# A change to a kernel

A Trainium2 kernel in raw Bass. Each change is traced through the code before it is run; then its result is given, and at the end why.

## The inputs

From the reference program:

~~~python
kernel_name = 'mk_prb_d1_jaxref_r8_69f707'
~~~

The reference program's inputs, by name, type and shape:

~~~text
L0_attn_x: float32 [16, 256, 128]
L0_attn_W: float32 [128, 128]
L0_attn_b: float32 [128]
L0_ffn_gate_w: float32 [8, 128]
L0_ffn_expert_bias: float32 [8]
L0_ffn_w_up: float32 [8, 176, 128]
L0_ffn_w_down: float32 [8, 128, 176]
L0_ffn_shared_w_up: float32 [176, 128]
L0_ffn_shared_w_down: float32 [128, 176]
~~~

## The kernel

This version passes the check below. Parts that the changes do not touch are left out, as marked.

~~~python
from contextlib import ExitStack
import concourse.bass as bass
from concourse import mybir
ALU = mybir.AluOpType
ACT = mybir.ActivationFunctionType
F32 = mybir.dt.float32
BF16 = mybir.dt.bfloat16
I32 = mybir.dt.int32
U32 = mybir.dt.uint32
P = 128
D = 128
S = 256
E = 8
HID = 176
TAIL = HID - P
NH = E * HID
KT = NH // P
Q = 2
TILES = 4
CH = TILES * P
LN_EPS = 1e-5
ATT_EPS = 1e-7
W_AT, REST_AT, B_AT, EB_AT, EARLY = 0, D, D + 64, D + 65, D + 65 + E
SUP_AT, SDOWN_AT, STAIL_AT, LATE = 0, P, P + D, P + D + D
def moe_attention_kernel(nc, x, early, late, up, down, out):
    NCH = x.shape[0]
    with ExitStack() as ctx:
        def sb(name, shape, dt=F32):
            return ctx.enter_context(nc.sbuf_tensor(name, shape, dt))
        def ps(name, shape, dt=F32):
            return ctx.enter_context(nc.psum_tensor(name, shape, dt))
        def sem(name):
            return ctx.enter_context(nc.semaphore(name))
# ... lines 34 to 48 left out
        inv_dist = sb("inv_dist", [P, 2 * P])
        decay = sb("decay", [P, 4 * P])
        minus_half = sb("minus_half", [P, TILES])
        eps = sb("eps", [P, 1])
        std = sb("std", [P, TILES])
        unused = sb("unused", [P, 2])
        x_sb = sb("x_sb", [P, NCH, TILES, D])
        stats = sb("stats", [P, 2, TILES, 6])
        meanvar = sb("meanvar", [P, 2, TILES, 2])
        var_eps = sb("var_eps", [P, TILES])
        neg_mean = sb("neg_mean", [P, 2, TILES])
        rstd = sb("rstd", [P, 2, TILES])
        xn = sb("xn", [P, NCH, TILES, D + 2])
        xnT = sb("xnT", [P, 4, CH])
        xnTb = sb("xnTb", [P, 4, CH], BF16)
        projT = sb("projT", [P, 2, CH])
        weighted = sb("weighted", [P, 2, Q, 2 * S])
        probs = sb("probs", [P, 2, Q, 2 * S])
        rowsum = sb("rowsum", [P, Q, 2])
        rownorm = sb("rownorm", [P, Q, 2])
        scaled = sb("scaled", [P, 2, 2, D])
        resid = sb("resid", [P, 2, TILES, D])
        final = sb("final", [P, NCH, TILES, D])
        gate_sign = sb("gate_sign", [P, 1])
        expneg = sb("expneg", [P, S])
        onep = sb("onep", [P, TILES, E])
        scores = sb("scores", [P, TILES, E])
        biased = sb("biased", [P, TILES, 2 * E])
        top8 = sb("top8", [P, TILES, E])
        pair = sb("pair", [P, TILES, E])
        marked = sb("marked", [P, TILES, 2 * E])
# ... lines 80 to 83 left out
        hiddenT = sb("hiddenT", [P, 2, TILES, KT, P], BF16)
        srelu = sb("srelu", [P, 2, CH])
        shidden = sb("shidden", [P, 2, CH])
        rest_relu = sb("rest_relu", [P, 2, S])
        rest_hidden = sb("rest_hidden", [P, 4, S])
        h_ps = ps("h_ps", [P, 3 * CH])
        dots_ps = ps("dots", [P, CH])
        small = ps("small", [P, CH])
        side = ps("side", [P, CH])
        out_ps = ps("out_ps", [P, 2 * CH])
        x_loaded = [sem(f"x_loaded{c}") for c in range(NCH)]
        x_first = [sem(f"x_first{h}") for h in range(2)]
        eps_set, std_made, first_rstd = sem("eps_set"), sem("std_made"), sem("first_rstd")
        decay_turned, decay_copied = sem("decay_turned"), sem("decay_copied")
        early_loaded, late_loaded = sem("early_loaded"), sem("late_loaded")
        up_cast, down_cast = sem("up_cast"), sem("down_cast")
        ident_step, ident_made = sem("ident_step"), sem("ident_made")
        iotas_made, ones_set, halves_set = sem("iotas_made"), sem("ones_set"), sem("halves_set")
        fillers_set, decay_step, inverse_made, decay_made = (
            sem("fillers_set"), sem("decay_step"), sem("inverse_made"), sem("decay_made"))
        stats_step, stats_ready, rstd_step, rstd_ready, xn_ready = (
            sem("stats_step"), sem("stats_ready"), sem("rstd_step"), sem("rstd_ready"), sem("xn_ready"))
        first_xn_ready, fourth_xn_ready = sem("first_xn_ready"), sem("fourth_xn_ready")
        first_half_made, first_half_taken = sem("first_half_made"), sem("first_half_taken")
        xT_made, xT_taken, xTb_ready = sem("xT_made"), sem("xT_taken"), sem("xTb_ready")
        top_found, pair_set, marks_set, hot_step = sem("top_found"), sem("pair_set"), sem("marks_set"), sem("hot_step")
        sign_step, sign_set = sem("sign_step"), sem("sign_set")
        rest_made, logits_taken, rest_taken, rest_squared = (
            sem("rest_made"), sem("logits_taken"), sem("rest_taken"), sem("rest_squared"))
        expT_made, expT_taken = sem("expT_made"), sem("expT_taken")
        proj_made, proj_taken = sem("proj_made"), sem("proj_taken")
        dots_made, dots_taken = sem("dots_made"), sem("dots_taken")
        tanh_done, exp_done, masked = sem("tanh_done"), sem("exp_done"), sem("masked")
        attn_made, attn_step, attn_taken = sem("attn_made"), sem("attn_step"), sem("attn_taken")
        attn_scaled, first_resid = sem("attn_scaled"), sem("first_resid")
        pool_squared = sem("pool_squared")
        second_scaled, second_resid = sem("second_scaled"), sem("second_resid")
        topk_step, gates_ready = sem("topk_step"), sem("gates_ready")
        h_made, h_taken, squared = sem("h_made"), sem("h_taken"), sem("squared")
        half_made, half_taken, half_squared = sem("half_made"), sem("half_taken"), sem("half_squared")
        ident_narrowed, turned, turned_taken = (
            sem("ident_narrowed"), sem("turned"), [sem(f"turned_taken{part}") for part in range(3)])
        hT_loaded = [[sem(f"hT_loaded{par}{t}") for t in range(TILES)] for par in range(2)]
        first_proj_made, first_proj_taken = sem("first_proj_made"), sem("first_proj_taken")
        second_xn_ready = sem("second_xn_ready")
        sup_made, sup_taken, sup_squared = sem("sup_made"), sem("sup_taken"), sem("sup_squared")
        out_made, sdown_made, final_ready, stored = sem("out_made"), sem("sdown_made"), sem("final_ready"), sem("stored")
        WARM = 10
        HALF = NH // 2
        PARTS = ((0, 4), (4, 8), (8, KT))
        K = 2
        MARK = 2.0 ** 127
        def wait(engine, s, value):
            if value > 0:
                engine.wait_ge(s, value)
        def exp_bank(c):
            return small[:, S:2 * S] if c else out_ps[:, CH:CH + S]
        def proj_bank(c):
            return small if c > 1 else side
        def attend_bank(c, q):
            return out_ps[:, CH:2 * CH] if c == 0 and q == 1 else side[:, :]
        LAST = NCH - 1
        def shared_bank(c):
            if c == 0:
                return out_ps[:, 0:CH]
            return (small if c == LAST else side)[:, :]
        def dots_bank(c, q):
            return out_ps[:, CH:2 * CH] if c == 0 and q == 1 else dots_ps[:, :]
        def out_bank(h):
            return out_ps[:, h * CH:h * CH + 2 * P]
        def out_at(c, t):
            if c == LAST and t == TILES - 1:
                return dots_ps[:, 0:P]
            return out_bank(t // 2)[:, (t % 2) * P:(t % 2 + 1) * P]
        def scores_at(c):
            if c > 0:
                return scores[:, :, :]
            return out_ps[:, 0:TILES * E].rearrange("p (t e) -> p t e", t=TILES)
        def turn_at(part):
            return h_ps[:, part * CH:(part + 1) * CH].bitcast(BF16)
        def squares(c, t):
            return TILES * c + t + 1 - (c > 0)
        def xns(c, t):
            return TILES * (c - 1) + t + 1 - 2 * (c > 1)
        def hT_count(c):
            return 16 * (c // 2 + 1)
        block = ctx.enter_context(nc.Block())
        @block.sync
        def _(sp):
            def load_x(c):
                sp.dma_start(x_sb[:, c, :, :].rearrange("p t d -> p (t d)"), x[c, :, :]).then_inc(x_loaded[c], 16)
            def turn(c, t):
                if c == 0 and t == TILES - 1:
                    sp.wait_ge(pool_squared, 1)
                else:
                    sp.wait_ge(squared, squares(c, t))
                wait(sp, out_made, TILES * (c - 2) + t + 1)
                sp.dma_start_transpose(hiddenT[:, c % 2, t, :, :], hidden[:, t, :]).then_inc(hT_loaded[c % 2][t], 16)
            def store_last(h):
                sp.wait_ge(final_ready, 2 * LAST + h + 1)
                sp.dma_start(out[LAST, :, 2 * h * D:(2 * h + 2) * D],
                             final[:, LAST, 2 * h:2 * h + 2, :].rearrange("p t d -> p (t d)")).then_inc(stored, 16)
            def store_tile(t):
                sp.wait_ge(final_ready, 2 * LAST + TILES - t + 1)
                sp.dma_start(out[LAST, :, t * D:(t + 1) * D], final[:, LAST, t, :]).then_inc(stored, 16)
            def store(c):
                sp.wait_ge(final_ready, 2 * (c + 1))
                sp.dma_start(out[c, :, :], final[:, c, :, :].rearrange("p t d -> p (t d)")).then_inc(stored, 16)
            sp.dma_start(x_sb[:, 0, 0:2, :].rearrange("p t d -> p (t d)"), x[0, :, 0:2 * D]).then_inc(x_first[0], 16)
            load_x(1)
            load_x(2)
            sp.dma_start(late_sb[:, :], late).then_inc(late_loaded, 16)
            for c in range(3, NCH):
                load_x(c)
            for k in range(1, NCH):
                turn(k - 1, 0)
                turn(k - 1, 1)
                turn(k - 1, 2)
                if k >= 2:
                    store(k - 2)
                turn(k - 1, 3)
            for t in range(TILES - 1):
                turn(LAST, t)
            store(LAST - 1)
            store_last(0)
            store_tile(3)
            store_tile(2)
            sp.wait_ge(stored, 16 * (NCH + 2))
        @block.gpsimd
        def _(pool):
            g = nc.gpsimd
            g.iota(dist_i[:, 0:2 * P], pattern=[[1, 2 * P]], base=0, channel_multiplier=-1).then_inc(iotas_made, 1)
            g.memset(ident[:, :], 0.0).then_inc(ident_step, 1)
            pool.wait_ge(ident_step, 1)
            g.affine_select(out=ident[:, :], in_=ident[:, :], compare_op=ALU.not_equal, fill=1.0, base=0,
                            pattern=[[-1, P]], channel_multiplier=1).then_inc(ident_made, 1)
            g.memset(minus_half[:, :], -0.5).then_inc(halves_set, 1)
            def rsqrt(c):
                wait(pool, rstd_ready, c - 1)
                pool.wait_ge(stats_ready, c + 1)
                g.tensor_scalar(var_eps[:, :], meanvar[:, c % 2, :, 1], LN_EPS, 1.0, ALU.add, ALU.mult
                                ).then_inc(rstd_step, 1)
                g.tensor_scalar(neg_mean[:, c % 2, :], meanvar[:, c % 2, :, 0], -1.0, 0.0, ALU.mult, ALU.add
                                ).then_inc(rstd_step, 1)
                pool.wait_ge(rstd_step, 2 * c)
                if c == 1:
                    pool.wait_ge(halves_set, 1)
                if c == 2:
                    pool.wait_ge(first_xn_ready, TILES - 1)
                elif c == 3:
                    pool.wait_ge(second_xn_ready, 2)
                g.tensor_tensor(rstd[:, c % 2, :], var_eps[:, :], minus_half[:, :], ALU.pow).then_inc(rstd_ready, 1)
            def normalize(c, at=0, to=TILES):
                pool.wait_ge(rstd_ready, c)
                for t in range(at, to):
                    g.tensor_scalar(xn[:, c, t, 0:D], x_sb[:, c, t, :], neg_mean[:, c % 2, t:t + 1],
                                    rstd[:, c % 2, t:t + 1], ALU.add, ALU.mult).then_inc(xn_ready, 1)
            def normalize_fourth():
                t = TILES - 1
                pool.wait_ge(first_rstd, 1)
                g.tensor_scalar(xn[:, 0, t, 0:D], x_sb[:, 0, t, :], meanvar[:, 0, t, 0:1],
                                rstd[:, 0, t:t + 1], ALU.subtract, ALU.mult).then_inc(fourth_xn_ready, 1)
            def make_gates(c):
                pool.wait_ge(marks_set, c + 1)
                g.tensor_scalar(hot[:, :, :], marked[:, :, 0:E], MARK, None, ALU.is_equal).then_inc(hot_step, 1)
                pool.wait_ge(hot_step, c)
                wait(pool, h_taken, TILES * (c - 1))
                g.tensor_tensor(gates[:, c % 2, :, :], hot[:, :, :], scores[:, :, :], ALU.mult).then_inc(gates_ready, 1)
            def finish_decay():
                pool.wait_ge(inverse_made, 1)
                for at in (3, 0):
                    g.affine_select(out=decay[:, at * P:(at + 1) * P], in_=decay[:, 0:P],
                                    compare_op=ALU.not_equal, fill=0.0, base=0, pattern=[[-1, P]],
                                    channel_multiplier=1).then_inc(decay_made, 1)
            def narrow(c):
                pool.wait_ge(xT_taken, c + 1)
                if c == 0:
                    pool.wait_ge(first_half_taken, 1)
                wait(pool, h_made, TILES * (c - 3))
                g.tensor_copy(xnTb[:, c % 4, :], xnT[:, c % 4, :]).then_inc(xTb_ready, 1)
            def mask(c, q):
                pool.wait_ge(exp_done, Q * c + q + 1)
                own = probs[:, c % 2, q, :].rearrange("p (n s) -> p n s", s=P)[:, 0:4:3, :]
                g.affine_select(out=own, in_=own, compare_op=ALU.not_equal, fill=0.0, base=0,
                                pattern=[[0, 2], [-1, P]], channel_multiplier=1).then_inc(masked, 1)
            def square_shared(c):
                pool.wait_ge(sup_taken, c + 1)
                wait(pool, sdown_made, c - 1)
                g.tensor_tensor(shidden[:, c % 2, :], srelu[:, c % 2, :], srelu[:, c % 2, :], ALU.mult
                                ).then_inc(sup_squared, 1)
            def add_x(c):
                pool.wait_ge(attn_scaled, c + 1)
                wait(pool, final_ready, 2 * (c - 1))
                g.tensor_tensor(resid[:, c % 2, 0:2, :], scaled[:, c % 2, :, :], x_sb[:, c, 0:2, :], ALU.add
                                ).then_inc(first_resid, 1)
            def add_second_x():
                pool.wait_ge(second_scaled, 1)
                g.tensor_tensor(resid[:, 0, 2:4, :], scaled[:, 1, :, :], x_sb[:, 0, 2:4, :], ALU.add
                                ).then_inc(second_resid, 1)
            def square_rest(c):
                pool.wait_ge(rest_taken, c + 1)
                wait(pool, sdown_made, c - 3)
                g.tensor_tensor(rest_hidden[:, c % 4, :], rest_relu[:, c % 2, :], rest_relu[:, c % 2, :], ALU.mult
                                ).then_inc(rest_squared, 1)
            def square_first_chunk_end():
                pool.wait_ge(h_taken, TILES)
                g.tensor_tensor(hidden[:, TILES - 1, :], gated[:, TILES - 1, :], gated[:, TILES - 1, :], ALU.mult
                                ).then_inc(pool_squared, 1)
            def narrow_ident():
                pool.wait_ge(ident_made, 1)
                g.tensor_copy(ident_b[:, :], ident[:, :]).then_inc(ident_narrowed, 1)
            g.memset(xn[:, :, :, D:D + 2], 1.0).then_inc(ones_set, 1)
            g.dma_start(upT[:, :], up).then_inc(up_cast, 16)
            finish_decay()
            g.dma_start(downT[:, :, :].rearrange("p k d -> p (k d)"), down).then_inc(down_cast, 16)
            normalize_fourth()
            narrow(0)
            rsqrt(1)
            normalize(1, 0, 2)
            rsqrt(2)
            normalize(2, 0, 3)
            narrow(1)
            normalize(2, 3, 4)
            mask(0, 0)
            mask(0, 1)
            square_rest(0)
            square_shared(0)
            mask(1, 0)
            make_gates(1)
            square_first_chunk_end()
            add_second_x()
            mask(1, 1)
            rsqrt(3)
            add_x(0)
            normalize(3)
            narrow(2)
            square_rest(1)
            mask(2, 0)
            make_gates(2)
            square_rest(2)
            narrow_ident()
            add_x(1)
            square_shared(1)
            mask(2, 1)
            narrow(3)
            for k in range(3, NCH + 1):
                f, c = k, k - 1
                add_x(c)
                if f < NCH:
                    square_rest(f)
                if k + 1 < NCH:
                    rsqrt(k + 1)
                if k + 1 < NCH:
                    normalize(k + 1)
                if f < NCH:
                    make_gates(f)
                square_shared(c)
                if f < NCH:
                    mask(f, 0)
                if f < NCH:
                    mask(f, 1)
                if k + 1 < NCH:
                    narrow(k + 1)
        @block.scalar
        def _(act):
            a = nc.scalar
            act.dma_start(x_sb[:, 0, 2:4, :].rearrange("p t d -> p (t d)"), x[0, :, 2 * D:4 * D]).then_inc(x_first[1], 16)
            act.dma_start(early_sb[:, :], early).then_inc(early_loaded, 16)
            def root():
                act.wait_ge(eps_set, 1)
                a.activation(unused[:, 0:1], eps[:, :], ACT.Sqrt)
                act.wait_ge(stats_ready, 1)
                a.activation(std[:, :], meanvar[:, 0, :, 1], ACT.Sqrt, bias=eps[:, :]).then_inc(std_made, 1)
                a.activation(unused[:, 1:2], eps[:, :], ACT.Exp)
            def take_xT(c):
                act.wait_ge(xT_made, c + 1)
                wait(act, sup_made, c - 3)
                wait(act, dots_made, Q * (c - 3))
                wait(act, xTb_ready, c - 3)
                if c == 0:
                    a.activation(xnT[:, 0, S:CH], dots_ps[:, 0:S], ACT.Copy).then_inc(xT_taken, 1)
                else:
                    a.activation(xnT[:, c % 4, :], small[:, :], ACT.Copy).then_inc(xT_taken, 1)
            def copy_decay():
                act.wait_ge(decay_turned, 1)
                a.activation(decay[:, 2 * P:3 * P], out_ps[:, 0:P], ACT.Copy).then_inc(decay_copied, 1)
            def exp_logits(c):
                act.wait_ge(rest_made, c + 1)
                if c == 0:
                    act.wait_ge(sign_set, 2)
                wait(act, expT_made, c)
                a.activation(expneg[:, :], small[:, 0:S], ACT.Exp, scale=gate_sign[:, :]).then_inc(logits_taken, 1)
            def relu_rest(c):
                act.wait_ge(rest_made, c + 1)
                wait(act, rest_squared, c - 1)
                a.activation(rest_relu[:, c % 2, :], small[:, 0:S], ACT.Relu).then_inc(rest_taken, 1)
            def take_pair(c):
                act.wait_ge(top_found, c + 1)
                if c == 0:
                    act.wait_ge(fillers_set, 2)
                wait(act, marks_set, c)
                a.activation(pair[:, :, 0:2], top8[:, :, 0:2], ACT.Copy).then_inc(pair_set, 1)
            def take_first_proj(half):
                act.wait_ge(early_loaded, 16)
                act.wait_ge(proj_made if half else first_proj_made, 1)
                cols = slice(half * S, (half + 1) * S)
                a.activation(projT[:, 0, cols], side[:, cols], ACT.Identity, bias=b_sb
                             ).then_inc(proj_taken if half else first_proj_taken, 1)
            def take_proj(c):
                act.wait_ge(proj_made, c + 1)
                wait(act, dots_made, Q * (c - 1))
                a.activation(projT[:, c % 2, :], proj_bank(c)[:, :], ACT.Identity, bias=b_sb).then_inc(proj_taken, 1)
            def take_tanh(c, q):
                act.wait_ge(dots_taken, Q * c + q + 1)
                a.activation(weighted[:, c % 2, q, :], weighted[:, c % 2, q, :], ACT.Tanh).then_inc(tanh_done, 1)
            def take_exp(c, q):
                act.wait_ge(tanh_done, Q * c + q + 1)
                wait(act, attn_made, Q * (c - 2) + q + 1)
                a.activation(probs[:, c % 2, q, :], weighted[:, c % 2, q, :], ACT.Exp).then_inc(exp_done, 1)
            def relu_shared(c):
                act.wait_ge(sup_made, c + 1)
                wait(act, sup_squared, c - 1)
                a.activation(srelu[:, c % 2, :], shared_bank(c), ACT.Relu).then_inc(sup_taken, 1)
            def scale_attention(c):
                act.wait_ge(attn_step, 2 * Q * c + 2)
                if c == 1:
                    act.wait_ge(second_resid, 1)
                wait(act, first_resid, c - 1)
                for t in range(2):
                    last = a.activation(scaled[:, c % 2, t, :], side[:, t * (D + 1):t * (D + 1) + D], ACT.Identity,
                                        scale=rownorm[:, 0, t:t + 1])
                last.then_inc(attn_scaled, 1)
            def scale_second():
                act.wait_ge(attn_step, 4)
                for t in range(2):
                    last = a.activation(scaled[:, 1, t, :], attend_bank(0, 1)[:, t * (D + 1):t * (D + 1) + D],
                                        ACT.Identity, scale=rownorm[:, 1, t:t + 1])
                last.then_inc(second_scaled, 1)
            def square_last():
                t = TILES - 1
                act.wait_ge(hT_loaded[(LAST - 1) % 2][t], hT_count(LAST - 1))
                act.wait_ge(half_taken, TILES)
                a.activation(hidden[:, t, 0:HALF], gated[:, t, 0:HALF], ACT.Square).then_inc(half_squared, 1)
                act.wait_ge(h_taken, TILES * NCH)
                a.activation(hidden[:, t, HALF:NH], gated[:, t, HALF:NH], ACT.Square).then_inc(squared, 1)
            def take_turned(part):
                at, to = PARTS[part]
                act.wait_ge(turned, part + 1)
                act.wait_ge(out_made, TILES * (LAST - 1))
                a.activation(hiddenT[:, LAST % 2, TILES - 1, at:to, :].rearrange("p j n -> p (j n)"),
                             turn_at(part)[:, 0:(to - at) * P], ACT.Copy).then_inc(turned_taken[part], 1)
            def square(c, t):
                act.wait_ge(h_taken, TILES * c + t + 1)
                if c >= 1:
                    act.wait_ge(hT_loaded[(c - 1) % 2][t], hT_count(c - 1))
                a.activation(hidden[:, t, :], gated[:, t, :], ACT.Square).then_inc(squared, 1)
            root()
            take_xT(0)
            copy_decay()
            take_first_proj(0)
# ... lines 444 to 446 left out
            take_pair(0)
            take_xT(1)
            take_tanh(0, 0)
            take_exp(0, 0)
# ... lines 451 to 458 left out
            relu_shared(0)
            take_xT(2)
            take_pair(1)
            take_exp(1, 0)
            scale_attention(0)
            square(0, 2)
            scale_second()
            relu_rest(2)
            exp_logits(2)
            take_tanh(1, 1)
            take_exp(1, 1)
            scale_attention(1)
            square(1, 0)
            take_proj(2)
            square(1, 1)
            take_pair(2)
            take_tanh(2, 0)
            take_exp(2, 0)
            square(1, 2)
            relu_shared(1)
            take_xT(3)
            take_tanh(2, 1)
            square(1, 3)
            take_exp(2, 1)
            for k in range(3, NCH):
                f, c = k, k - 1
                exp_logits(f)
                relu_rest(f)
                scale_attention(c)
                square(c, 0)
                square(c, 1)
                take_proj(f)
                take_pair(f)
                relu_shared(c)
                square(c, 2)
                take_tanh(f, 0)
                if f + 1 < NCH:
                    take_xT(f + 1)
                take_exp(f, 0)
                square(c, 3)
                take_tanh(f, 1)
                take_exp(f, 1)
            square(LAST, 0)
            scale_attention(LAST)
            square(LAST, 1)
            relu_shared(LAST)
            square(LAST, 2)
            square_last()
            take_turned(0)
            take_turned(2)
        @block.vector
        def _(dve):
            v = nc.vector
            def set_constants():
                v.memset(eps[:, :], LN_EPS).then_inc(eps_set, 1)
                v.memset(gate_sign[:, :], 0.0).then_inc(sign_step, 1)
                v.memset(biased[:, :, E:2 * E], -MARK).then_inc(fillers_set, 1)
                v.memset(pair[:, :, 2:E], -MARK).then_inc(fillers_set, 1)
                dve.wait_ge(sign_step, 1)
                for at in (0, 64):
                    v.memset(gate_sign[at:at + E, :], -1.0).then_inc(sign_set, 1)
            def decay_distance():
                dve.wait_ge(iotas_made, 1)
                v.scalar_tensor_tensor(out=dist[:, :], in0=dist_i[:, :], scalar=-1.0, in1=dist_i[:, :],
                                       op0=ALU.mult, op1=ALU.max).then_inc(decay_step, 1)
                dve.wait_ge(decay_step, 1)
                v.tensor_scalar(inv_dist[:, :], dist[:, :], ATT_EPS, None, ALU.add).then_inc(decay_step, 1)
                dve.wait_ge(decay_step, 2)
            def decay_inverse(at, to):
                v.reciprocal(decay[:, at:to], inv_dist[:, at:to]).then_inc(inverse_made, 1)
            def norm_stats(c):
                order = (2, 3, 0, 1) if c == 0 else range(TILES)
                if c > 0:
                    dve.wait_ge(x_loaded[c], 16)
                for t in order:
                    if c == 0 and t % 2 == 0:
                        dve.wait_ge(x_first[t // 2], 16)
                    v.bn_stats(stats[:, c % 2, t, :], x_sb[:, c, t, :]).then_inc(stats_step, 1)
                dve.wait_ge(stats_step, TILES * (c + 1))
                if c == 2:
                    dve.wait_ge(first_xn_ready, TILES - 1)
                    dve.wait_ge(fourth_xn_ready, 1)
                elif c == 3:
                    dve.wait_ge(second_xn_ready, 2)
                for t in range(TILES):
                    last = v.bn_aggr(meanvar[:, c % 2, t, :], stats[:, c % 2, t, :])
                last.then_inc(stats_ready, 1)
            def normalize_first():
                dve.wait_ge(std_made, 1)
                v.reciprocal(rstd[:, 0, :], std[:, :]).then_inc(first_rstd, 1)
                dve.wait_ge(first_rstd, 1)
                for t in range(TILES - 1):
                    v.tensor_scalar(xn[:, 0, t, 0:D], x_sb[:, 0, t, :], meanvar[:, 0, t, 0:1],
                                    rstd[:, 0, t:t + 1], ALU.subtract, ALU.mult).then_inc(first_xn_ready, 1)
            def normalize_second(t):
                dve.wait_ge(rstd_ready, 1)
                v.tensor_scalar(xn[:, 1, t, 0:D], x_sb[:, 1, t, :], meanvar[:, 1, t, 0:1],
                                rstd[:, 1, t:t + 1], ALU.subtract, ALU.mult).then_inc(second_xn_ready, 1)
            def take_first_half():
                dve.wait_ge(first_half_made, 1)
                v.tensor_copy(xnT[:, 0, 0:S], small[:, 0:S]).then_inc(first_half_taken, 1)
            def then(c, k):
                dve.wait_ge(topk_step, K * c + k)
            def route_one(c):
                dve.wait_ge(expT_made, c + 1)
                v.tensor_scalar(onep[:, :, :].rearrange("p (h i) e -> p i h e", h=2),
                                exp_bank(c).rearrange("p (i h n) -> p i h n", i=2, h=2)[:, :, :, 0:E],
                                1.0, None, ALU.add).then_inc(expT_taken, 1)
            def route_scores(c):
                dve.wait_ge(expT_taken, c + 1)
                wait(dve, gates_ready, c)
                if c == 0:
                    dve.wait_ge(decay_copied, 1)
                v.reciprocal(scores_at(c), onep[:, :, :]).then_inc(topk_step, 1)
            def route_bias(c):
                if c == 0:
                    dve.wait_ge(early_loaded, 16)
                then(c, 1)
                bias = ebias.rearrange("p (a e) -> p a e", a=1).to_broadcast([P, TILES, E])
                if c == 0:
                    dve.wait_ge(fillers_set, 2)
                v.tensor_tensor(biased[:, :, 0:E], scores_at(c), bias, ALU.add).then_inc(topk_step, 1)
            def route_top(c):
                then(c, 2)
                wait(dve, pair_set, c)
                for t in range(TILES):
                    last = v.max(top8[:, t, :], biased[:, t, 0:E])
                last.then_inc(top_found, 1)
            def route_mark(c):
                dve.wait_ge(pair_set, c + 1)
                wait(dve, hot_step, c - 1)
                for t in range(TILES):
                    last = v.match_replace(marked[:, t, 0:E + 6], pair[:, t, :], biased[:, t, 0:E + 6], MARK)
                last.then_inc(marks_set, 1)
            def route_gates_first():
                dve.wait_ge(marks_set, 1)
                v.scalar_tensor_tensor(out=gates[:, 0, :, :], in0=marked[:, :, 0:E], scalar=MARK, in1=scores_at(0),
                                       op0=ALU.is_equal, op1=ALU.mult).then_inc(gates_ready, 1)
            def weigh(c, q):
                if c == 0 and q == 0:
                    dve.wait_ge(decay_made, 2)
                    dve.wait_ge(decay_copied, 1)
                dve.wait_ge(dots_made, Q * c + q + 1)
                wait(dve, exp_done, Q * (c - 2) + q + 1)
                v.tensor_tensor(weighted[:, c % 2, q, :], dots_bank(c, q), decay[:, :], ALU.mult
                                ).then_inc(dots_taken, 1)
            def gate(c, t):
                dve.wait_ge(h_made, TILES * c + t + 1)
                if t == 0:
                    dve.wait_ge(gates_ready, c + 1)
                if c == 1 and t == TILES - 1:
                    dve.wait_ge(pool_squared, 1)
                elif c >= 1:
                    dve.wait_ge(squared, squares(c - 1, t))
                share = gates[:, c % 2, t, :].rearrange("p (e a) -> p e a", a=1).to_broadcast([P, E, HID])
                v.scalar_tensor_tensor(out=gated[:, t, :].rearrange("p (e h) -> p e h", e=E),
                                       in0=h_ps[:, 0:NH].rearrange("p (e h) -> p e h", e=E), scalar=0.0, in1=share,
                                       op0=ALU.max, op1=ALU.mult).then_inc(h_taken, 1)
            def gate_halves(t):
                dve.wait_ge(squared, squares(LAST - 1, t))
                for half in range(2):
# ... lines 620 to 627 left out
                    v.scalar_tensor_tensor(out=gated[:, t, cols].rearrange("p (e h) -> p e h", e=E // 2),
                                           in0=h_ps[:, cols].rearrange("p (e h) -> p e h", e=E // 2), scalar=0.0,
                                           in1=share, op0=ALU.max, op1=ALU.mult
                                           ).then_inc(h_taken if half else half_taken, 1)
            def attend_sums(c, q):
                dve.wait_ge(attn_made, Q * c + q + 1)
                if q == 0:
                    wait(dve, attn_scaled, c)
                sums = attend_bank(c, q)[:, 0:2 * (D + 1)].rearrange("p (t n) -> p t n", t=2)[:, :, D]
                v.tensor_scalar(rowsum[:, q, :], sums, ATT_EPS, None, ALU.add).then_inc(attn_step, 1)
            def attend_norm(c, q):
                dve.wait_ge(attn_step, 2 * (Q * c + q) + 1)
                v.reciprocal(rownorm[:, q, :], rowsum[:, q, :]).then_inc(attn_step, 1)
            def attend(c):
                dve.wait_ge(attn_step, 2 * (Q * c + 1) + 2)
                for t in range(2):
                    last = v.scalar_tensor_tensor(
                        out=resid[:, c % 2, 2 + t, :], in0=attend_bank(c, 1)[:, t * (D + 1):t * (D + 1) + D],
                        scalar=rownorm[:, 1, t:t + 1], in1=x_sb[:, c, 2 + t, :],
                        op0=ALU.mult, op1=ALU.add)
                last.then_inc(attn_taken, 1)
# ... lines 649 to 663 left out
            def finish_tile(t):
                dve.wait_ge(out_made, TILES * LAST + (TILES if t == 2 else TILES - 1))
                dve.wait_ge(attn_taken, LAST)
                v.tensor_tensor(final[:, LAST, t, :], out_at(LAST, t), resid[:, LAST % 2, t, :], ALU.add
                                ).then_inc(final_ready, 1)
# ... lines 669 to 758 left out
            attend_norm(LAST, 1)
            finish(LAST, 0)
            attend(LAST)
            finish_tile(3)
            finish_tile(2)
        @block.tensor
        def _(pe):
            t_ = nc.tensor
            def transpose_x(c):
                if c == 0:
                    pe.wait_ge(ident_made, 1)
                if c == 1:
                    pe.wait_ge(rest_taken, 1)
                elif c == 2:
                    pe.wait_ge(expT_taken, 2)
                elif c > 2:
                    pe.wait_ge(proj_taken, c)
                for t in range(TILES):
                    if c == 0 and t < TILES - 1:
                        pe.wait_ge(first_xn_ready, t + 1)
                    elif c == 0:
                        pe.wait_ge(fourth_xn_ready, 1)
                    else:
                        pe.wait_ge(second_xn_ready, t - 1) if c == 1 and t > 1 else pe.wait_ge(xn_ready, xns(c, t))
                    bank, at = (dots_ps, t * P - S) if c == 0 and t >= 2 else (small, t * P)
                    last = t_.transpose(bank[:, at:at + P], xn[:, c, t, 0:D], ident[:, :])
                    if c == 0 and t == 1:
                        last.then_inc(first_half_made, 1)
                last.then_inc(xT_made, 1)
            def turn_decay():
                pe.wait_ge(inverse_made, 3)
                t_.transpose(out_ps[:, 0:P], decay[:, P:2 * P], ident[:, :]).then_inc(decay_turned, 1)
            def rest(c):
                if c == 0:
                    pe.wait_ge(early_loaded, 16)
                    pe.wait_ge(first_half_taken, 1)
                for h in range(2):
                    if c > 0 or h == 1:
                        pe.wait_ge(xT_taken, c + 1)
                    last = t_.matmul(small[64 * h:64 * h + 64, 0:S], restT, xnT[:, c % 4, h * S:(h + 1) * S],
                                     start=True, stop=True)
                last.then_inc(rest_made, 1)
            def transpose_exp(c):
                pe.wait_ge(logits_taken, c + 1)
                if c > 0:
                    pe.wait_ge(rest_taken, c + 1)
                for i in range(2):
                    last = t_.transpose(exp_bank(c)[:, i * P:(i + 1) * P], expneg[:, i * P:(i + 1) * P], ident[:, :])
                last.then_inc(expT_made, 1)
            def project_first(half):
                pe.wait_ge(early_loaded, 16)
                if half:
                    pe.wait_ge(xT_taken, 1)
                else:
                    pe.wait_ge(first_half_taken, 1)
                cols = slice(half * S, (half + 1) * S)
                t_.matmul(side[:, cols], W_sb, xnT[:, 0, cols], start=True, stop=True
                          ).then_inc(proj_made if half else first_proj_made, 1)
            def project(c):
                if c == 1:
                    pe.wait_ge(proj_taken, 1)
                    pe.wait_ge(xT_taken, 2)
                elif c > 1:
                    pe.wait_ge(expT_taken, c + 1)
                t_.matmul(proj_bank(c)[:, :], W_sb, xnT[:, c % 4, :], start=True, stop=True).then_inc(proj_made, 1)
            def dots(c, q):
                if c == 0 and q == 0:
                    pe.wait_ge(first_proj_taken, 1)
                else:
                    pe.wait_ge(proj_taken, c + 1)
                if c == 0 and q == 1:
                    pe.wait_ge(expT_taken, 1)
                if c == 1 and q == 0:
                    pe.wait_ge(dots_taken, 1)
                elif c > 0:
                    pe.wait_ge(dots_taken, Q * c + q)
                for k in range(2):
                    at = q * S + k * P
                    last = t_.matmul(dots_bank(c, q)[:, k * S:(k + 1) * S], xnT[:, c % 4, at:at + P],
                                     projT[:, c % 2, q * S:(q + 1) * S], start=True, stop=True)
                last.then_inc(dots_made, 1)
            def attend(c, q):
                pe.wait_ge(masked, Q * c + q + 1)
                if c == 0 and q == 0:
                    pe.wait_ge(ones_set, 1)
                if q == 0:
                    if c == 0:
                        pe.wait_ge(proj_taken, 2)
                    elif c == 1:
                        pe.wait_ge(attn_scaled, 1)
                    else:
                        pe.wait_ge(sup_taken, c)
                elif c == 0:
                    pe.wait_ge(dots_taken, 2)
                else:
                    pe.wait_ge(attn_scaled, c + 1)
                for t in range(2):
# ... lines 856 to 860 left out
            def shared_main(c):
                if c == 0:
                    pe.wait_ge(late_loaded, 16)
                    pe.wait_ge(gates_ready, 1)
                if c == LAST:
                    pe.wait_ge(proj_taken, c + 1)
                elif c > 0:
                    pe.wait_ge(attn_taken, c)
                t_.matmul(shared_bank(c), supT, xnT[:, c % 4, :], start=True, stop=True).then_inc(sup_made, 1)
            def up_tile(c, t):
                if c == 0 and t == 0:
                    pe.wait_ge(up_cast, 16)
                if t == 0:
                    pe.wait_ge(xTb_ready, c + 1)
                wait(pe, h_taken, TILES * c + t)
                for at in range(0, NH, CH):
                    to = min(at + CH, NH)
                    last = t_.matmul(h_ps[:, at:to], xnTb[:, c % 4, t * P:(t + 1) * P], upT[:, at:to],
                                     start=True, stop=True)
                last.then_inc(h_made, 1)
            def up_by_bank(t):
                if t == 0:
                    pe.wait_ge(xTb_ready, NCH)
                for bank, at in enumerate(range(0, NH, CH)):
                    to = min(at + CH, NH)
# ... lines 886 to 908 left out
            def shared_down_main(c):
                pe.wait_ge(sup_squared, c + 1)
                for t in range(TILES):
                    last = t_.matmul(out_at(c, t), shidden[:, c % 2, t * P:(t + 1) * P], sdown_main,
                                     start=False, stop=(t < 2 and c < LAST), skip_group_check=True)
                last.then_inc(sdown_made, 1)
            def down_tile(c, t):
                if c == 0 and t == 0:
                    pe.wait_ge(down_cast, 16)
                    pe.wait_ge(sup_taken, 1)
                if t == 0:
                    wait(pe, final_ready, 2 * c - 1)
                pe.wait_ge(hT_loaded[c % 2][t], hT_count(c))
                for j in range(KT):
                    last = t_.matmul(out_at(c, t), hiddenT[:, c % 2, t, j, :], downT[:, j, :],
                                     start=(t == 0 and j == 0 and c < LAST),
                                     stop=((t >= 2 or c == LAST) and j == KT - 1), skip_group_check=True)
                last.then_inc(out_made, 1)
            def turn_last():
                pe.wait_ge(ident_narrowed, 1)
                for part, (at, to) in enumerate(PARTS):
                    if part == 0:
                        pe.wait_ge(half_squared, 1)
                        pe.wait_ge(half_taken, TILES)
                    if part == 1:
                        pe.wait_ge(squared, squares(LAST, TILES - 1))
                    for j in range(at, to):
                        last = t_.transpose(turn_at(part)[:, (j - at) * P:(j - at + 1) * P],
                                            hidden[:, TILES - 1, j * P:(j + 1) * P], ident_b[:, :])
                    last.then_inc(turned, 1)
            def down_last():
                t = TILES - 1
                for part, (at, to) in enumerate(PARTS):
                    pe.wait_ge(turned_taken[part], 1)
                    for j in range(at, to):
                        last = t_.matmul(out_at(LAST, t), hiddenT[:, LAST % 2, t, j, :], downT[:, j, :],
                                         start=False, stop=(j == KT - 1), skip_group_check=True)
                last.then_inc(out_made, 1)
            def warm_up():
                pe.wait_ge(ident_made, 1)
                for _ in range(WARM):
                    t_.matmul(out_ps[:, 0:P], ident[:, :], ident[:, :], start=True, stop=True)
# ... lines 951 to 974 left out
            rest(2)
            up_tile(1, 0)
            attend(1, 0)
            down_tile(0, 1)
            shared_down_rest(0)
            transpose_exp(2)
            up_tile(1, 1)
            shared_down_main(0)
            project(2)
            attend(1, 1)
            up_tile(1, 2)
            dots(2, 0)
            down_tile(0, 2)
            down_tile(0, 3)
            up_tile(1, 3)
            transpose_x(3)
            dots(2, 1)
            shared_main(1)
            down_tile(1, 0)
            down_tile(1, 1)
            for k in range(3, NCH):
                f, c, o = k, k - 1, k - 2
                up_tile(c, 0)
                attend(c, 0)
                shared_down_rest(o)
                rest(f)
                up_tile(c, 1)
                shared_down_main(o)
                down_tile(o, 2)
                transpose_exp(f)
                attend(c, 1)
                project(f)
                up_tile(c, 2)
                shared_main(c)
                dots(f, 0)
                down_tile(o, 3)
                up_tile(c, 3)
                if f + 1 < NCH:
                    transpose_x(f + 1)
                dots(f, 1)
                down_tile(c, 0)
                down_tile(c, 1)
            c, o = LAST, LAST - 1
            up_by_bank(0)
            attend(c, 0)
            shared_main(c)
            up_by_bank(1)
            shared_down_rest(o)
            shared_down_main(o)
            up_by_bank(2)
            attend(c, 1)
            down_tile(o, 2)
            down_tile(o, 3)
            up_by_bank(3)
# ... lines 1029 to 1035 left out
def kernel(**inputs):
    import numpy as _np
    import concourse.bacc as _bacc
    from concourse import mybir as _mybir
    from concourse.bass_utils import run_bass_kernel_spmd as _run
    get = {n: _np.asarray(a) for n, a in inputs.items()}
    f32 = _np.float32
    x = get["L0_attn_x"]
    NB = x.shape[0]
    NCH = NB // Q
# ... lines 1046 to 1063 left out
    for name, a in (("x", x_in), ("early", early), ("late", late), ("up", up), ("down", down)):
        a = _np.ascontiguousarray(a)
        arrays[f"in_{name}"] = a
        args.append(nc.dram_tensor(f"in_{name}", a.shape, _mybir.dt.from_np(a.dtype), kind="ExternalInput").ap())
    args.append(nc.dram_tensor("out_y", (NCH, P, TILES * D), _mybir.dt.float32, kind="ExternalOutput").ap())
# ... lines 1069 to 1073 left out
~~~

## The check

Each version is built for the chip and then run in the instruction-level simulator with its race detector on. The run must end, and the outputs must be finite and agree with the reference within bounds. A version can fail by a data race, a semaphore race, a deadlock, NaN or inf, wrong values, a read of memory that it has not written, or a refusal by the build. The simulator fills memory that was never written with NaN and refuses most reads of bytes that still belong to an earlier tile.

## Change 1, to the kernel above

~~~diff
--- before.py
+++ after.py
@@ -5,6 +5,7 @@
 ACT = mybir.ActivationFunctionType
 F32 = mybir.dt.float32
 BF16 = mybir.dt.bfloat16
+U16 = mybir.dt.uint16
 I32 = mybir.dt.int32
 U32 = mybir.dt.uint32
 P = 128
@@ -61,6 +62,8 @@
         xn = sb("xn", [P, NCH, TILES, D + 2])
         xnT = sb("xnT", [P, 4, CH])
         xnTb = sb("xnTb", [P, 4, CH], BF16)
+        planes = sb("planes", [P, 2, 2, TILES, D], U16)
+        planesT = sb("planesT", [P, 2, 2, CH], U16)
         projT = sb("projT", [P, 2, CH])
         weighted = sb("weighted", [P, 2, Q, 2 * S])
         probs = sb("probs", [P, 2, Q, 2 * S])
@@ -106,6 +109,8 @@
         first_xn_ready, fourth_xn_ready = sem("first_xn_ready"), sem("fourth_xn_ready")
         first_half_made, first_half_taken = sem("first_half_made"), sem("first_half_taken")
         xT_made, xT_taken, xTb_ready = sem("xT_made"), sem("xT_taken"), sem("xTb_ready")
+        planes_split, planes_turned, xT_merged = (
+            sem("planes_split"), [sem(f"planes_turned{par}") for par in range(2)], sem("xT_merged"))
         top_found, pair_set, marks_set, hot_step = sem("top_found"), sem("pair_set"), sem("marks_set"), sem("hot_step")
         sign_step, sign_set = sem("sign_step"), sem("sign_set")
         rest_made, logits_taken, rest_taken, rest_squared = (
@@ -132,6 +137,7 @@
         HALF = NH // 2
         PARTS = ((0, 4), (4, 8), (8, KT))
         K = 2
+        BY_DMA = 3
         MARK = 2.0 ** 127
         def wait(engine, s, value):
             if value > 0:
@@ -167,6 +173,10 @@
             return TILES * (c - 1) + t + 1 - 2 * (c > 1)
         def hT_count(c):
             return 16 * (c // 2 + 1)
+        def merges(c):
+            return c - BY_DMA + 1
+        def planes_count(c):
+            return 16 * ((c - BY_DMA) // 2 + 1)
         block = ctx.enter_context(nc.Block())
         @block.sync
         def _(sp):
@@ -179,6 +189,13 @@
                     sp.wait_ge(squared, squares(c, t))
                 wait(sp, out_made, TILES * (c - 2) + t + 1)
                 sp.dma_start_transpose(hiddenT[:, c % 2, t, :, :], hidden[:, t, :]).then_inc(hT_loaded[c % 2][t], 16)
+            def turn_planes(c):
+                sp.wait_ge(planes_split, merges(c))
+                wait(sp, xT_merged, merges(c - 2))
+                sp.dma_start_transpose(
+                    planesT[:, c % 2, :, :].rearrange("p h (t n) -> p (h t) n", n=P),
+                    planes[:, c % 2, :, :, :].rearrange("p h t d -> p (h t d)")
+                ).then_inc(planes_turned[c % 2], 16)
             def store_last(h):
                 sp.wait_ge(final_ready, 2 * LAST + h + 1)
                 sp.dma_start(out[LAST, :, 2 * h * D:(2 * h + 2) * D],
@@ -198,6 +215,10 @@
             for k in range(1, NCH):
                 turn(k - 1, 0)
                 turn(k - 1, 1)
+                if k == 2:
+                    turn_planes(3)
+                elif 2 < k < NCH - 1:
+                    turn_planes(k + 1)
                 turn(k - 1, 2)
                 if k >= 2:
                     store(k - 2)
@@ -255,8 +276,24 @@
                     g.affine_select(out=decay[:, at * P:(at + 1) * P], in_=decay[:, 0:P],
                                     compare_op=ALU.not_equal, fill=0.0, base=0, pattern=[[-1, P]],
                                     channel_multiplier=1).then_inc(decay_made, 1)
+            def split(c):
+                pool.wait_ge(xn_ready, xns(c, TILES - 1))
+                wait(pool, planes_turned[c % 2], planes_count(c) - 16)
+                g.tensor_copy(planes[:, c % 2, :, :, :],
+                              xn[:, c, :, 0:D].bitcast(U16).rearrange("p t (d h) -> p h t d", h=2)
+                              ).then_inc(planes_split, 1)
+            def merge(c):
+                pool.wait_ge(planes_turned[c % 2], planes_count(c))
+                wait(pool, sup_made, c - 3)
+                wait(pool, dots_made, Q * (c - 3))
+                wait(pool, xTb_ready, c - 3)
+                g.tensor_copy(xnT[:, c % 4, :].bitcast(U16).rearrange("p (n h) -> p h n", h=2),
+                              planesT[:, c % 2, :, :]).then_inc(xT_merged, 1)
             def narrow(c):
-                pool.wait_ge(xT_taken, c + 1)
+                if c < BY_DMA:
+                    pool.wait_ge(xT_taken, c + 1)
+                else:
+                    pool.wait_ge(xT_merged, merges(c))
                 if c == 0:
                     pool.wait_ge(first_half_taken, 1)
                 wait(pool, h_made, TILES * (c - 3))
@@ -317,6 +354,7 @@
             add_x(0)
             normalize(3)
             narrow(2)
+            split(3)
             square_rest(1)
             mask(2, 0)
             make_gates(2)
@@ -324,22 +362,26 @@
             narrow_ident()
             add_x(1)
             square_shared(1)
+            merge(3)
             mask(2, 1)
             narrow(3)
             for k in range(3, NCH + 1):
                 f, c = k, k - 1
                 add_x(c)
+                if k + 1 < NCH:
+                    rsqrt(k + 1)
+                    normalize(k + 1)
                 if f < NCH:
                     square_rest(f)
                 if k + 1 < NCH:
-                    rsqrt(k + 1)
-                if k + 1 < NCH:
-                    normalize(k + 1)
+                    split(k + 1)
                 if f < NCH:
                     make_gates(f)
                 square_shared(c)
                 if f < NCH:
                     mask(f, 0)
+                if k + 1 < NCH:
+                    merge(k + 1)
                 if f < NCH:
                     mask(f, 1)
                 if k + 1 < NCH:
@@ -476,7 +518,6 @@
             take_exp(2, 0)
             square(1, 2)
             relu_shared(1)
-            take_xT(3)
             take_tanh(2, 1)
             square(1, 3)
             take_exp(2, 1)
@@ -492,8 +533,6 @@
                 relu_shared(c)
                 square(c, 2)
                 take_tanh(f, 0)
-                if f + 1 < NCH:
-                    take_xT(f + 1)
                 take_exp(f, 0)
                 square(c, 3)
                 take_tanh(f, 1)
@@ -771,8 +810,6 @@
                     pe.wait_ge(rest_taken, 1)
                 elif c == 2:
                     pe.wait_ge(expT_taken, 2)
-                elif c > 2:
-                    pe.wait_ge(proj_taken, c)
                 for t in range(TILES):
                     if c == 0 and t < TILES - 1:
                         pe.wait_ge(first_xn_ready, t + 1)
@@ -792,8 +829,11 @@
                 if c == 0:
                     pe.wait_ge(early_loaded, 16)
                     pe.wait_ge(first_half_taken, 1)
+                if c >= BY_DMA:
+                    pe.wait_ge(proj_taken, c)
+                    pe.wait_ge(xT_merged, merges(c))
                 for h in range(2):
-                    if c > 0 or h == 1:
+                    if 0 < c < BY_DMA or c == 0 and h == 1:
                         pe.wait_ge(xT_taken, c + 1)
                     last = t_.matmul(small[64 * h:64 * h + 64, 0:S], restT, xnT[:, c % 4, h * S:(h + 1) * S],
                                      start=True, stop=True)
@@ -987,7 +1027,6 @@
             down_tile(0, 2)
             down_tile(0, 3)
             up_tile(1, 3)
-            transpose_x(3)
             dots(2, 1)
             shared_main(1)
             down_tile(1, 0)
@@ -1009,8 +1048,6 @@
                 dots(f, 0)
                 down_tile(o, 3)
                 up_tile(c, 3)
-                if f + 1 < NCH:
-                    transpose_x(f + 1)
                 dots(f, 1)
                 down_tile(c, 0)
                 down_tile(c, 1)
~~~

### Trace

1. Hunks in order.
- `U16` added.
- SBUF `planes` [P,2,2,TILES,D] and `planesT` [P,2,2,CH], both uint16, 4 KiB per partition each.
- Semaphores `planes_split`, `planes_turned[0..1]`, `xT_merged`.
- `BY_DMA = 3`, `merges(c) = c-2`, `planes_count(c) = 16*((c-3)//2+1)`.
- SP: `turn_planes(c)`, a transposing DMA `planes` to `planesT`, after `turn(k-1, 1)` for k = 2..NCH-2.
- Pool: `split(c)` (`xn` to `planes`), `merge(c)` (`planesT` to `xnT[:, c % 4]`); `narrow(c)` waits on `xT_merged` for c >= 3; `split(3)`, `merge(3)` placed; loop moves `rsqrt`/`normalize` ahead of `square_rest`.
- ACT: `take_xT(c)` gone for c >= 3.
- PE: `transpose_x(c)` gone for c >= 3; `rest(c)` takes `proj_taken >= c` and `xT_merged`.

2. Layout. `split` writes `planes[p,h,t,d]` as half h of `xn[p,t,d]`. The transpose views the input as eight blocks (h,t) of 128 columns, output `[p,(h t),n]`, so `planesT[d,h,t*128+n] = planes[n,h,t,d]`. `merge` writes half h of word `t*128+n` in partition d, which equals what `transpose_x` produced. The dtype is 2-byte, the destination is SBUF, the partition count is 128. The Trainium skill, DMA: Bandwidth & Descriptors, names bf16 and fp16 for the transpose; acceptance of uint16 by the build is a residual risk. All transposes stay on SP, one stream. uint16 values survive an fp32 path exactly. Space: 8 KiB more; the total cannot be formed (lines 34 to 48, 80 to 83 are left out).

3. Counts. `xns(3,3) = 8+4-2 = 10`; increments of `xn_ready`: 2 (chunk 1) + 4 + 4 = 10. `xns(4,3) = 14` agrees. `planes_count`: c=3 16, c=4 16, c=5 32, c=6 32; parity 1 carries c=3,5, parity 0 carries c=4,6. `split(5)` waits `planes_turned[1] >= 16`, the DMA of chunk 3 having read `planes`. `turn_planes(5)` waits `xT_merged >= merges(3) = 1`, so `planesT` slot 1 is free. One DMA per parity is in flight at a time. The last `turn_planes` is k = NCH-2, c = LAST, matching pool's last `split`/`merge`. Counts agree.

4. Readers of `xnT` slot c%4. `rest(c)` waits `xT_merged >= c-2`; `narrow(c)` likewise. `project(c)` waits `expT_taken >= c+1`, behind `transpose_exp(c)`, `exp_logits(c)` and `rest_made`. `dots` and `shared_main` come later on PE. For the overwrite, `merge(4)` into slot 0 waits `sup_made >= 1`, `dots_made >= 2`, `xTb_ready >= 1`, the waits of `take_xT`. Closed.

5. Deadlock, first trips. SP `turn_planes(3)` needs `split(3)`, which sits behind `add_x(0)`, `normalize(3)`, `narrow(2)`; none of these needs `turn(1,2)` or later. `merge(3)` follows `square_shared(1)`, needing `shared_main(1)`, placed on PE after `down_tile(0,3)`, whose turns precede. The DMA needs SP past `turn(1,1)`, which needs `square(1,1)`, early on ACT. For k=3, `merge(4)` follows `mask(3,0)` and needs `turn(2,1)`: `square(2,1)` and `out_made >= 2`, both earlier than `take_exp(3,0)`. `narrow(4)` follows `mask(3,1)` as before. `turn(2,2)` behind `turn_planes(4)` needs `split(4)`, behind `square_rest(3)` and `relu_rest(3)`; PE needs that turn only at `down_tile(2,2)` in trip k=4. `rsqrt(k+1)` now precedes `square_rest(f)`; the place of `norm_stats` in the DVE order is left out. No cycle shows in the printed lines.

6. Waits lost with the removed blocks. `transpose_x(c>2)` carried `proj_taken >= c` (moved to `rest`) and `xn_ready` (now in `split`). The old `rest(c)` wait on `xT_taken` also tied PE to ACT's progress up to `take_xT(c)`; that tie is gone. The writers and readers of bank `small` need a fresh trace.
- `rest(3)` writes `small[:, 0:S]`. Earlier readers: `relu_rest(2)`, `exp_logits(2)`, `route_one(2)`, `take_proj(2)`. `proj_taken >= 3` is `take_proj(2)` (increments: `take_first_proj(1)`, `take_proj(1)`, `take_proj(2)`); `project(2)` waited `expT_taken >= 3`, and `transpose_exp(2)` waited `logits_taken`, `rest_taken`. Closed; k=4 repeats with 4.
- `transpose_exp(f)` waits `logits_taken` and `rest_taken >= f+1`; `project(f)` waits `expT_taken >= f+1`. Both closed.
- Last chunk: `shared_main(LAST)` writes `small` after `proj_taken >= LAST+1`. Formerly the same; no `take_xT` followed. Closed.
- `exp_logits(f)` and `relu_rest(f)` read `small` on ACT; DVE's `route_one(f)` reads after `expT_made`, which is behind both.

7. Other effects of the lost tie. Between `rest(f)` and the next PE wait on ACT sit `up_tile(c,1)`, `shared_down_main(o)`, `down_tile(o,2)`, each with its own waits on `h_taken`, `sup_squared`, `hT_loaded`. In addition `merge(f)` follows `mask(f-1,0)` on Pool for f >= 4, and that mask waited `exp_done` for `take_exp(f-1,0)`, later on ACT than the old `take_xT(f)`. For f=3, `merge(3)` follows `square_shared(1)`, which waited `sup_taken >= 2`, that is `relu_shared(1)`, the instruction just before the old `take_xT(3)`. The tie is restored through Pool. In the other direction, `take_xT(c)` made ACT wait on `xT_made`, `sup_made`, `dots_made`, `xTb_ready`. Its ACT successors are `take_tanh(2,1)` (`dots_taken`), `square` (`h_taken`, `hT_loaded`), `take_exp(f,0)` (`tanh_done`, `attn_made >= Q*(c-2)+q+1`). `take_tanh` rewrites `weighted` after `weigh`, which waited `exp_done`. `take_proj(c)` keeps `dots_made >= Q*(c-1)`. Each buffer holds its own guard.

8. The Pool reorder. `rsqrt(4)` writes `var_eps` after `rstd_ready >= 3`, and `neg_mean[:, 0]`, `rstd[:, 0]`, last read by `normalize(2)`. No wait names `xn_ready` there. Formerly the order ran `normalize(2)`, `xn_ready`, `transpose_x(2)`, `take_xT(2)`, `narrow(2)`'s wait. Is it still held for later chunks? `split(3)` waits `xn_ready >= 10` on Pool before `rsqrt(4)` and `rsqrt(5)`; `split(4)` waits 14 before `rsqrt(6)`. Held.

9. `meanvar` and `stats`. `norm_stats(c)` for c >= 4 overwrites `meanvar[:, c % 2]`, read by `rsqrt(c-2)`, with no named wait. Formerly DVE learned of it through `route_one` or `weigh` chains behind `rest(c-2)` and `xT_taken`. Now `rest(c-2)` waits `xT_merged`, behind `planes_turned`, `planes_split`, `xn_ready`, `rstd_ready`, and `rstd_step >= 2c`, which covers both reads. The chain is preserved provided `norm_stats(c)` sits after a chunk c-2 consumer on DVE; that order is left out.

10. `split` reads `xn` written by `normalize` on the same engine. The Trainium skill, GPSIMD Engine Reference, warns that consecutive Pool instructions are no barrier; `pool.wait_ge(xn_ready, xns(c, TILES - 1))` supplies the wait. `narrow` after `merge` has `xT_merged`. `split` covers columns 0:D only, all written, and fills the whole slot; the DMA fills the whole `planesT` slot.

11. Weighing. No race, miscount or cycle follows from the printed lines. Remaining risks, in order: a build refusal of the uint16 transpose or of the SBUF growth, then an order hidden in the omitted DVE lines. The riskiest new access is `merge(c)` overwriting `xnT[:, c % 4]` from the DMA's output, closed by `pool.wait_ge(planes_turned[c % 2], planes_count(c))` and the `sup_made`, `dots_made`, `xTb_ready` waits; `rest(c)` on `small` is closed by `pe.wait_ge(proj_taken, c)`. The version is expected to pass.

Verdict before the run: it passes the check (chance of passing: 70 in 100).

### Result

The version passed the check.

## Why change 1 passed

A near version produced NaN or inf:

~~~text
NonfiniteError: planes has 267 nan elements, 0.203704833984375%
~~~

From that version to this one:

~~~diff
--- before.py
+++ after.py
@@ -194,6 +194,6 @@
                 wait(sp, xT_merged, merges(c - 2))
                 sp.dma_start_transpose(
-                    planesT[:, c % 2, :, :].bitcast(BF16).rearrange("p h (t n) -> p (h t) n", n=P),
-                    planes[:, c % 2, :, :, :].bitcast(BF16).rearrange("p h t d -> p (h t d)")
+                    planesT[:, c % 2, :, :].rearrange("p h (t n) -> p (h t) n", n=P),
+                    planes[:, c % 2, :, :, :].rearrange("p h t d -> p (h t d)")
                 ).then_inc(planes_turned[c % 2], 16)
             def store_last(h):
~~~

The change carries fp32 `xn` through a DMA transpose that the Trainium skill, DMA: Bandwidth & Descriptors, limits to 2-byte elements. `split` cuts each word into two 16-bit halves, `turn_planes` transposes them, and `merge` rejoins them. A half is raw bits. The low half holds low mantissa bits, which can form any pattern.

The type under which those halves are read is the weakest place. `planes` and `planesT` are allocated as `U16`, and `turn_planes` passes `planes[:, c % 2, :, :, :].rearrange("p h t d -> p (h t d)")` with no cast, so every pattern is an ordinary integer.

The near version put `.bitcast(BF16)` on both operands of that `dma_start_transpose`. Read as bf16, a low half whose eight exponent bits are all ones and whose seven mantissa bits are not all zero decodes as NaN. The message reads "planes has 267 nan elements, 0.203704833984375%": 267 of 131072, the size of one slot, 128 × 2 × 4 × 128. The simulator rejects NaN in the float source of this DMA transpose, and the uint16 view avoids that; the rule comes from the message, which names the tensor, and the diff alters only the operands of that DMA, the one instruction that read `planes` as bf16.

The same skill page lists bf16 and fp16 for the transpose, while the build and simulator accepted uint16. A uint16 transpose on the chip is not run.

The trace in hindsight. Step 9 has two wrong indices, neither of which changes its conclusion. For c = 4, `rest(c-2)` is `rest(2)`, which still waits on `xT_taken` and not on `xT_merged`. The wait in `rsqrt(c-2)` is `rstd_step` >= 2*(c-2), not 2c. Steps 2 to 4 and 6 decided it: layout, counts (`xns(3,3)` = 10, `planes_count` 16, 16, 32, 32) and the waits on `xnT` and `small` recount correctly. Step 2 listed uint16 only as a build risk; it did not note that the integer view keeps raw halves from reading as NaN. The result settles, for build and simulator, acceptance of uint16, the SBUF space, and the DVE order. Steps 5 and 9 rested on the left-out DVE order, step 2 on left-out allocations. Step 2's "survive an fp32 path exactly" assumed the Pool copy's path; the matching outputs support only that the halves survive exactly in simulation, not the path.

To carry over. When fp32 data is split into 16-bit halves to pass through a 2-byte DMA transpose, check the dtype of every operand that reads the halves: a bf16 view makes some low halves NaN to the simulator, while a uint16 view passed there and is not run on the chip.
